# A change to a kernel

A Trainium2 kernel in raw Bass. Each change is traced through the code before it is run; then its result is given, and at the end why.

## The inputs

From the reference program:

~~~python
kernel_name = 'mk_flamingo_gated_d2_seqx_r4_61b352'
~~~

The reference program's inputs, by name, type and shape:

~~~text
x: float32 [4, 512, 512]
ctx_1024: float32 [4, 512, 256]
g_xattn: float32 [2]
g_ffn: float32 [2]
L0_xattn_Wq: float32 [128, 256]
L0_xattn_bq: float32 [128]
L0_xattn_Wk: float32 [128, 256]
L0_xattn_bk: float32 [128]
L0_ffn_pweight: float32 [512, 512, 4]
L0_ffn_nweight: float32 [512, 512, 4]
L0_ffn_exps: float32 [4]
L0_ffn_bexps: float32 [4]
L0_ffn_mask_weight: float32 [4]
L0_ffn_scale: float32 [1]
L0_ffn_pbias: float32 [512, 4]
L0_ffn_nbias: float32 [512, 4]
L0_ffn_biasscale: float32 [1]
L1_xattn_Wq: float32 [512, 2048]
L1_xattn_Wk: float32 [256, 2048]
L1_xattn_Wv: float32 [256, 2048]
L1_xattn_Wo: float32 [2048, 512]
L1_xattn_gq: float32 [128]
L1_xattn_gk: float32 [128]
L1_ffn_topk_idx: int32 [2, 256, 4]
L1_ffn_topk_weight: float32 [2, 256, 4]
L1_ffn_gate_weight: float32 [16, 352, 512]
L1_ffn_up_weight: float32 [16, 352, 512]
L1_ffn_down_weight: float32 [16, 512, 352]
~~~

## The kernel

This version passes the check below. Parts that the changes do not touch are left out, as marked.

~~~python
from contextlib import ExitStack
import concourse.bass as bass
from concourse import mybir
F32 = mybir.dt.float32
F32R = mybir.dt.float32r
I32 = mybir.dt.int32
ALU = mybir.AluOpType
ACT = mybir.ActivationFunctionType
AX_X = mybir.AxisListType.X
P = 128
B, S, D, C = 4, 512, 512, 256
NT = S // P
DT = D // P
CT = C // P
H, HD = 16, 128
NBITS = 4
E, I, TOPK = 16, 352, 4
PAIRS = NT * TOPK
NB = (NT * P * TOPK + E * (P - 1)) // P
NBW = 32
IT = -(-I // P)
HALF = I // 2
GU = 2 * DT * HALF
DN = IT * D
HW = IT * P
ITEMS = [(h, 0) for h in range(H)] + [(h, b) for h in range(H) for b in range(1, B)]
NI = len(ITEMS)
T0 = H + 4
# ... lines 29 to 34 left out
NVEC = NBIAS + NBITS * DT
def stages(text):
# ... lines 37 to 54 stand in the diff
def numbered(kinds, order):
    found, n = {}, 0
    for key in order:
        if key[0] in kinds:
            found[key] = n
# ... lines 60 to 67 stand in the diff
NORMS = [key for key in ACT_ORDER if key[0] in "df"]
LAST_TURN = {this: TURN[last[0].upper(), last[1]] for last, this in zip(NORMS, NORMS[1:])}
WIDE, _ = numbered("CE", L0_ORDER)
PROB, _ = numbered("ST", L0_ORDER)
# ... lines 72 to 75 left out
def fresh(t):
    return 0 <= t < NI and (t == 0 or ITEMS[t][0] != ITEMS[t - 1][0])
def deferred(t):
    return not (T0 <= t <= T0 + NB) and t not in (LAST[0] + 2, T0 - 1, LAST_SCORES, LAST_VALUES)
SET = [sum(fresh(s) for s in range(t + 1)) - 1 for t in range(NI)]
# ... lines 81 to 83 left out
def flamingo_kernel(nc, x, xT, ctxT, vecs, w0, bits, w1, w_gu, w_dn, topk_idx, topk_w, x0_dram, rows_dram, y_dram, out):
    x_tiles = x.rearrange("(b i p) d -> b p i d", b=B, p=P)
    out_tiles = out.rearrange("(b i p) d -> b p i d", b=B, p=P)
    with ExitStack() as ctx:
        def sb(name, shape, dt=F32):
            return ctx.enter_context(nc.sbuf_tensor(name, shape, dt))
        def sem(name):
            return ctx.enter_context(nc.semaphore(name))
        def hi_lo(name, shape):
            return [sb(f"{name}_{part}", shape, F32R) for part in ("hi", "lo")]
        def f32(ap):
            return ap.bitcast(F32)
        with nc.sbuf_tensor("x_round", [P, NT * D], F32R) as x_round:
            pass
        x_sb = sb("x_sb", [P, B, NT, D])
        with nc.sbuf_tensor("xnT_raw", [P, 2, B * DT * S], F32) as xnT_raw:
            pass
        xnT = hi_lo("xnT", [P, B, DT, S])
# ... lines 102 to 119 left out
        xn = sb("xn", [P, NT, D])
        stage = sb("stage", [P, 4, S])
        kv_raw = sb("kv_raw", [P, NT, 2 * HD])
        ident = sb("ident", [P, P])
# ... lines 124 to 132 left out
        mean_var = sb("mean_var", [P, B, NT, 2])
        var_eps = sb("var_eps", [P, NT])
        rstd = sb("rstd", [P, B, NT])
        ln_shift = sb("ln_shift", [P, B, NT])
# ... lines 137 to 150 left out
        h_row = sb("h_row", [P, HW])
# ... lines 152 to 162 left out
        idx_f, token, count, blocks, first, ends, slot_f, block_f, pos_f = (
            h_row[:, PAIRS * n:PAIRS * (n + 1)] for n in range(9))
        block_e = h_row[:, PAIRS * 9:PAIRS * 9 + NBW]
        expert_of = wo[1][:, 0:PAIRS * E].rearrange("p (c e) -> p c e", c=PAIRS)
        before = wo[1][:, PAIRS * E:PAIRS * E + P]
        every = wo[1][:, PAIRS * E + P:PAIRS * E + 2 * P]
# ... lines 169 to 172 left out
        scratch = stage[:, 3, P:P + PAIRS * E].rearrange("p (c e) -> p c e", c=PAIRS)
# ... lines 174 to 181 left out
        s_bank = [ctx.enter_context(nc.psum_tensor(f"s_bank{i}", [P, 512], F32)) for i in range(2)]
        t_bank = [ctx.enter_context(nc.psum_tensor(f"t_bank{i}", [P, 512], F32)) for i in range(2)]
# ... lines 184 to 194 stand in the diff
            return (w_bank + s_bank)[i] if t == LAST_VALUES else w_bank[i % 2]
        def energy_bank(b, i):
# ... lines 197 to 209 left out
        stats_ready, shift_ready = sem("stats_ready"), sem("shift_ready")
        split_hi, split_lo = sem("split_hi"), sem("split_lo")
        bit_tanh, bit_diff, bit_added = sem("bit_tanh"), sem("bit_diff"), sem("bit_added")
        wf_hi, wf_lo, bias_spread = sem("wf_hi"), sem("wf_lo"), sem("bias_spread")
        moments, var_ready, rstd_ready, xn_ready, turned, turned_hi, turned_lo = (
            sem("moments"), sem("var_ready"), sem("rstd_ready"), sem("xn_ready"), sem("turned"), sem("turned_hi"),
            sem("turned_lo"))
# ... lines 217 to 219 left out
        wide_mm, wide_added, bias_added = sem("wide_mm"), sem("wide_added"), sem("bias_added")
        xT_hi, xT_lo, row_gains, mean_turned = sem("xT_hi"), sem("xT_lo"), sem("row_gains"), sem("mean_turned")
        wq_hi, wq_lo, wkv_hi, wkv_lo, wo_hi, wo_lo = (
            sem("wq_hi"), sem("wq_lo"), sem("wkv_hi"), sem("wkv_lo"), sem("wo_hi"), sem("wo_lo"))
        kv_mm, kv_first, kv_second, k_squares, k_scaled, v_hi, v_lo = (
            sem("kv_mm"), sem("kv_first"), sem("kv_second"), sem("k_squares"), sem("k_scaled"), sem("v_hi"), sem("v_lo"))
        kT_mm, kT_hi, kT_lo = sem("kT_mm"), sem("kT_hi"), sem("kT_lo")
        q_mm, q_hi, q_lo, q_squared, sq_lo, q_ss_mm, q_ss_own, q_ss_out, q_scale_ready = (
            sem("q_mm"), sem("q_hi"), sem("q_lo"), sem("q_squared"), sem("sq_lo"), sem("q_ss_mm"), sem("q_ss_own"),
# ... lines 229 to 234 stand in the diff
            sem("blocks_ready"), sem("columns_ready"), sem("expert_ready"), sem("ranks_mm"), sem("place_ready"), sem("table_mm"),
            sem("table_ready"))
        rows_ready, pad_ready, a_hi, a_lo, b_hi, b_lo, d_hi, d_lo = (
            sem("rows_ready"), sem("pad_ready"), sem("a_hi"), sem("a_lo"), sem("b_hi"), sem("b_lo"), sem("d_hi"),
            sem("d_lo"))
        rows_mm, rows_hi, rows_lo, a_mm, b_mm, tanh_ready, gate_ready, h_ready, h_turned, h_hi, h_lo, d_mm, y_copied, y_added = (
            sem("rows_mm"), sem("rows_hi"), sem("rows_lo"), sem("a_mm"), sem("b_mm"), sem("tanh_ready"), sem("gate_ready"),
            sem("h_ready"), sem("h_turned"), sem("h_hi"), sem("h_lo"), sem("d_mm"), sem("y_copied"), sem("y_added"))
        def wait(eng, s, value):
            if isinstance(value, int) and value <= 0:
                return
            eng.wait_ge(s, value)
        def need(eng, s, per, t, c):
            wait(eng, s, per * t + c)
# ... lines 249 to 378 left out
        def _(pe):
            def product(dst, left, right, first=True, last=True):
                (lh, ll), (rh, rl) = left, right
                pe.matmul(dst, lh, rl, start=first, stop=False)
                pe.matmul(dst, lh, rh, start=False, stop=False)
# ... lines 384 to 399 stand in the diff
                last.then_inc(kT_mm, 1)
            def step(t):
# ... lines 402 to 408 stand in the diff
                def scores(i):
# ... lines 410 to 417 left out
                def probs(i):
                    if not score:
                        return
# ... lines 421 to 426 stand in the diff
                        last = pe.transpose(prob_bank(t, i)[:, j * P:(j + 1) * P], prob[:, i, j * P:(j + 1) * P],
                                            ident[:])
# ... lines 429 to 447 left out
                def project_out(i):
                    if not value:
# ... lines 450 to 461 stand in the diff
                        need(pe, w_added, 4, w, i if packed else i - 1)
                    product(w_bank[0][:] if packed else out_bank(t, i)[:], [a[:, i * P:(i + 1) * P] for a in oT],
                            [a[:] for a in wo]).then_inc(w_mm, 1)
                def key_value(half):
# ... lines 466 to 478 stand in the diff
                            last = product(j_bank[1 - half][:, a * 2 * HD:(a + 1) * 2 * HD],
                                           [c[:, ITEMS[t][1], cj, t0:t0 + P] for c in cT],
                                           [c[:, cj, :] for c in wkv], cj == 0, cj == CT - 1)
                    last.then_inc(kv_mm, 1)
                def query(tiles):
# ... lines 484 to 490 stand in the diff
                                       [a[:, ITEMS[t][1], dj, :] for a in xnT], dj == 0, dj == DT - 1)
                    if DT - 1 in tiles:
                        last.then_inc(q_mm, 1)
                def query_squares():
# ... lines 495 to 518 stand in the diff
                    last.then_inc(table_mm, 1)
# ... lines 520 to 555 left out
                def project_down():
# ... lines 557 to 565 left out
                    for j in range(IT):
                        here = [a[:, j * P:(j + 1) * P] for a in hT]
                        for n, (of, to, at, width) in enumerate(pieces):
                            if of == j:
                                half = n // 2
# ... lines 571 to 576 stand in the diff
                    scores(1)
# ... lines 578 to 589 left out
                if t == LAST_VALUES:
# ... lines 591 to 593 left out
                        project_out(i)
# ... lines 595 to 615 stand in the diff
                if packed:
# ... lines 617 to 627 left out
                else:
                    project_out(1)
                    key_turn()
# ... lines 631 to 638 stand in the diff
                    for i in range(NT):
# ... lines 640 to 664 left out
                elif kind in "CE":
# ... lines 666 to 673 left out
                    for j in range(DT):
# ... lines 675 to 685 stand in the diff
        def _(act):
            def copy_hi(dst, src):
                return nc.scalar.copy(dst, src)
# ... lines 689 to 696 left out
            def split_wkv(t):
                act.wait_ge(wkv_in, 16 * (SET[t] + 1))
                need(act, kv_mm, 2, t - 1, 2)
                copy_hi(wkv[0][:, :, :].rearrange("p a c -> p (a c)"), stage[:, 0, :]).then_inc(wkv_hi, 1)
            def split_wq(t):
                act.wait_ge(wq_in, 16 * (SET[t] + 1))
                need(act, q_mm, 1, t - 1, 1)
                copy_hi(wq[0][:], stage[:, 1, :]).then_inc(wq_hi, 1)
            def split_wo(t):
# ... lines 706 to 709 left out
                copy_hi(wo[0][:], stage[:, 2, :]).then_inc(wo_hi, 1)
            def step(t):
# ... lines 712 to 718 stand in the diff
                    need(act, s_max, 4, u, i + 1)
# ... lines 720 to 723 left out
                def probs_hi(i):
                    if not score:
                        return
                    need(act, p_turned, 4, u, i + 1)
                    copy_hi(probT[0][:, :, i * P:(i + 1) * P],
                            prob_bank(t, i)[:].rearrange("p (j q) -> p j q", j=4)).then_inc(p_hi, 1)
                def values_hi():
                    if not value:
# ... lines 732 to 737 stand in the diff
                    need(act, w_mm, 4, w - 1, 4)
                    copy_hi(oT[0][:, half * S // 2:(half + 1) * S // 2], value_bank(half)).then_inc(o_hi, 1)
# ... lines 740 to 747 left out
                def second_rows():
                    if not proj:
                        return
                    need(act, kv_mm, 2, t, 2)
                    nc.scalar.copy(kv_raw[:, 2:4, :],
                                   j_bank[0][:].rearrange("p (a c) -> p a c", a=2)).then_inc(kv_second, 1)
# ... lines 754 to 769 left out
                def query_hi():
                    if not proj:
                        return
                    need(act, q_mm, 1, t, 1)
                    need(act, s_mm, 4, t - 2, 4)
                    copy_hi(qT[0][:, t % 2, :], j_bank[1][:]).then_inc(q_hi, 1)
                def key_hi():
                    if not proj:
                        return
                    need(act, kT_mm, 1, t, 1)
                    nc.scalar.activation(kv[0][:, t % 2, 0, :], t_bank[0][:], ACT.Copy,
                                         scale=gain[:]).then_inc(kT_hi, 1)
# ... lines 782 to 824 left out
                def inner_hi():
# ... lines 826 to 829 left out
                    copy_hi(hT[0], w_bank[1][:, 0:HW]).then_inc(h_hi, 1)
                def key_parts():
# ... lines 832 to 842 stand in the diff
                    values_hi()
# ... lines 844 to 850 left out
                if t == LAST_VALUES:
# ... lines 852 to 857 stand in the diff
                rows_to_hi()
# ... lines 859 to 874 left out
                else:
                    softmax(0)
                    values_hi()
# ... lines 878 to 890 stand in the diff
                probs_hi(2)
# ... lines 892 to 902 left out
            for kind, b in ACT_ORDER:
# ... lines 904 to 957 left out
                elif kind in "df":
                    act.wait_ge(shift_ready, SHIFT["C" if kind == "d" else "E", b] + 1)
                    for i in range(NT):
                        if XN[kind, b]:
# ... lines 962 to 978 stand in the diff
        def _(dve):
            done = [0]
            def then_wait(ins):
                done[0] += 1
                ins.then_inc(dve_own, 1)
                dve.wait_ge(dve_own, done[0])
            def lower(dst, src, hi):
                return nc.vector.tensor_tensor(dst, src, hi, ALU.subtract)
            def statistics(b, i, n):
                wait(dve, moments, n - 3)
                nc.vector.bn_stats(stats[:, n % 4, :], x_sb[:, b, i, :]).then_inc(stats_ready, 1)
            def mean_variance(b, i, n):
                dve.wait_ge(stats_ready, n + 1)
                nc.vector.bn_aggr(mean_var[:, b, i, :], stats[:, n % 4, :]).then_inc(moments, 1)
            def batch_moments(b, first):
                for i in range(NT):
                    statistics(b, i, first + i)
                for i in range(NT):
                    mean_variance(b, i, first + i)
# ... lines 998 to 1035 left out
            def experts():
# ... lines 1037 to 1041 left out
                then_wait(nc.vector.tensor_tensor(
                    expert_of, idx_f.unsqueeze(2).to_broadcast([P, PAIRS, E]),
# ... lines 1044 to 1068 stand in the diff
                then_wait(nc.vector.tensor_scalar(block_f, block_f, -ROUND, None, ALU.add))
                then_wait(nc.vector.tensor_tensor(pos_f, slot_f, block_f, ALU.subtract))
# ... lines 1071 to 1080 left out
            def tokens_in():
                nc.vector.tensor_tensor(token_in, block_of,
                                        token.unsqueeze(2).to_broadcast([P, PAIRS, NBW]), ALU.mult).then_inc(
                                            place_ready, 1)
            def spot(i):
                c = slice(TOPK * i, TOPK * (i + 1))
                nc.vector.scalar_tensor_tensor(
                    out=place[i], in0=pos_f[:, c].unsqueeze(2).to_broadcast([P, TOPK, P]), scalar=float(P),
                    in1=column.unsqueeze(1).to_broadcast([P, TOPK, P]), op0=ALU.mult, op1=ALU.is_equal).then_inc(
                        place_ready, 1)
            def tokens():
                dve.wait_ge(table_mm, 1)
                nc.vector.tensor_copy(slot_token[:], w_bank[1][:, 0:NBW]).then_inc(table_ready, 1)
            def step(t):
# ... lines 1095 to 1101 stand in the diff
                        return
                    need(dve, s_mm, 4, u, i + 1)
                    nc.vector.tensor_reduce(neg_max[:, u % 2, i:i + 1], score_bank(t, i)[:], AX_X, ALU.max,
                                            negate=True).then_inc(own_max, 1)
# ... lines 1106 to 1140 left out
                def probs_lo(i):
                    if not score:
                        return
                    need(dve, p_hi, 4, u, i + 1)
                    hi, lo = [a[:, :, i * P:(i + 1) * P] for a in probT]
                    lower(lo, prob_bank(t, i)[:].rearrange("p (j q) -> p j q", j=4), f32(hi)).then_inc(p_lo, 1)
# ... lines 1147 to 1176 left out
                def query_lo():
                    if not proj:
                        return
                    need(dve, q_hi, 1, t, 1)
                    lower(qT[1][:, t % 2, :], j_bank[1][:], f32(qT[0][:, t % 2, :])).then_inc(q_lo, 1)
# ... lines 1182 to 1194 left out
                def copy_y():
                    if not down:
                        return
                    dve.wait_ge(d_mm, b)
                    wait(dve, y_out, 16 * (b - 1))
                    nc.vector.tensor_copy(y_row, w_bank[0][:]).then_inc(y_copied, 1)
# ... lines 1201 to 1214 left out
                def inner_lo():
                    if not up:
# ... lines 1217 to 1222 stand in the diff
                    n = TOPK * combine + k
# ... lines 1224 to 1230 left out
                    nc.vector.scalar_tensor_tensor(out=here, in0=taken(combine, k), scalar=pair_w[:, n:n + 1],
                                                   in1=here, op0=ALU.mult, op1=ALU.add).then_inc(y_added, 1)
# ... lines 1233 to 1238 stand in the diff
                    maximum(0)
# ... lines 1240 to 1275 left out
                else:
                    squares_out()
                    maximum(0)
                    maximum(1)
# ... lines 1280 to 1310 stand in the diff
                    inner(0)
# ... lines 1312 to 1328 left out
                else:
# ... lines 1330 to 1345 stand in the diff
                    query_lo()
# ... lines 1347 to 1354 left out
            for kind, b in DVE_ORDER:
# ... lines 1356 to 1394 left out
                elif kind in "CE":
# ... lines 1396 to 1403 left out
                    else:
                        dve.wait_ge(bias_added, NT * b + i + 1)
# ... lines 1406 to 1411 stand in the diff
                        mean_variance(b, i - 1, moment - 1)
                    if i == NT - 1:
                        mean_variance(b, i, moment)
                elif kind == "G":
# ... lines 1416 to 1423 left out
                    else:
                        dve.wait_ge(bit_added, b)
# ... lines 1426 to 1431 stand in the diff
                    step(b)
# ... lines 1433 to 1435 left out
        def _(pool):
            def lower(dst, src, hi):
                return nc.gpsimd.tensor_tensor(dst, src, hi, ALU.subtract)
            def inverse_deviations(n, b):
                pool.wait_ge(moments, NT * (n + 1))
                wait(pool, rstd_ready, n)
                nc.gpsimd.tensor_tensor(var_eps[:], mean_var[:, b, :, 1], eps[:], ALU.add).then_inc(var_ready, 1)
                pool.wait_ge(var_ready, n + 1)
                nc.gpsimd.tensor_tensor(rstd[:, b, :], var_eps[:], minus_half[:], ALU.pow).then_inc(
                    rstd_ready, 1)
# ... lines 1446 to 1449 left out
            def lower_wkv(t):
                lower_weights([a[:, :, :].rearrange("p a c -> p (a c)") for a in wkv], 0, SET[t], wkv_hi, wkv_lo)
            def lower_wq(t):
                lower_weights([a[:] for a in wq], 1, SET[t], wq_hi, wq_lo)
# ... lines 1454 to 1460 left out
            def step(t):
# ... lines 1462 to 1518 left out
                def squares_lo():
                    if not proj:
# ... lines 1521 to 1544 stand in the diff
                    take_rows(0)
# ... lines 1546 to 1555 stand in the diff
                                   channel_multiplier=1, allow_small_or_imprecise_dtypes=True).then_inc(
# ... lines 1557 to 1591 left out
                elif kind == "G":
                    at = 2 * (b % 2)
                    pool.wait_ge(bit_tanh, b + 1)
                    nc.gpsimd.tensor_tensor(stage[:, at, :], stage[:, at, :], stage[:, at + 1, :],
                                            ALU.subtract).then_inc(bit_diff, 1)
# ... lines 1597 to 1602 stand in the diff
                step(t)
# ... lines 1604 to 1618 left out
    w0 = np.stack([a[n].T.reshape(CT, P, P).transpose(1, 0, 2) for n in ("L0_xattn_Wq", "L0_xattn_Wk")], axis=1)
# ... lines 1620 to 1627 left out
    down = np.zeros((E, IT * P, D), a["L1_ffn_down_weight"].dtype)
# ... lines 1629 to 1644 left out
    x0 = nc.dram_tensor("x0", (S, D), F32, kind="Internal").ap()
# ... lines 1646 to 1648 left out
~~~

## The check

Each version is built for the chip and then run in the instruction-level simulator with its race detector on. The run must end, and the outputs must be finite and agree with the reference within bounds. A version can fail by a data race, a semaphore race, a deadlock, NaN or inf, wrong values, a read of memory that it has not written, or a refusal by the build. The simulator fills memory that was never written with NaN and refuses most reads of bytes that still belong to an earlier tile. The race detector takes semaphore waits and drains, with what follows from them, as order. Queue order serves between TensorE's matmuls and transposes, except in the row-tile case below; on another engine it does not order a compute instruction's write after an earlier compute instruction's read, whatever the distance. It also counts as data races, when nothing orders them, two engines on one PSUM bank and 32-partition quadrant, reads included; two matmuls from different row tiles of one tiling mode into one bank and quadrant; and two Pool instructions in which different Q7 cores both read or both write the same 16 partitions, the cores being counted from each operand's start partition. A wait on an engine's compute instruction covers its earlier compute instructions. Most reads of SBUF or PSUM bytes last written under another tensor's name are refused, padding included.

## Change 1, to the kernel above

~~~diff
--- before.py
+++ after.py
@@ -37,18 +37,19 @@
     return [(word[0], int(word[1:])) for word in text.split()]
 L0_ORDER = stages("""
     Q0 R0 S0 T0 Q1 P0 S1 C0 C1 T1 C2 C3 P1 Q2 C4 C5 S2 C6 T2 C7 Q3 P2 D0 C8 C9 S3 C10 T3 C11 P3 D1 C12 C13 C14 C15
-    E0 E1 E2 E3 D2 E4 E5 E6 E7 D3 E8 E9 F1 E10 E11 F0 E12 E13 F2 E14 E15 X0 x0 F3 X1""")
+    E0 E1 E2 E3 D2 E4 E5 E6 E7 D3 E8 E9 r0 F0 E10 E11 k0 E12 E13
+    q0 x0 E14 E15 X1""")
 ACT_ORDER = stages("""
     K0 K1 K2 Q0 G0 R0 K3 S0 T0 A0 Q1 A1 P0 A2 A3 S1 K4 A4 A5 G1 T1 P1 K5 A6 Q2 A7 G2 d0 A8 G3 S2 A9 G4 W0 G5 A10 T2
-    G6 G7 P2 Q3 A11 A12 A13 G8 W1 d1 G9 G10 S3 D0 G11 T3 G12 W2 P3 G13 A14 G14 G15 A15 W3 D1 d2 D2 d3 D3 f1 F1 f0 F0
-    H0 f2 F2 X0 f3 x0 F3 z0 X1""")
+    G6 G7 P2 Q3 A11 A12 A13 G8 W1 d1 G9 G10 S3 D0 G11 T3 G12 W2 P3 G13 A14 G14 G15 A15 W3 D1 d2 D2 H0 d3 D3 f0 F0
+    k0 q0 z0 x0 X1""")
 DVE_ORDER = stages("""
     Y0 K0 K1 K2 Z0 Q0 R0 S0 G0 T0 m0 Q1 P0 S1 m1 C0 C1 T1 C2 C3 P1 G1 Q2 m2 G2 S2 C4 G3 C5 T2 G4 C6 G5 C7 G6 P2 G7
-    Q3 m3 G8 C8 S3 G9 C9 G10 T3 G11 D0 P3 G12 C10 G13 C11 G14 C12 G15 C13 C14 C15 E0 E1 D1 E2 E3 D2 E4 E5 E6 E7 D3
-    E8 E9 F1 E10 E11 F0 E12 E13 F2 E14 E15 X0 F3 x0 X1""")
+    Q3 m3 G8 C8 S3 G9 C9 G10 T3 G11 D0 P3 G12 C10 G13 C11 G14 C12 G15 C13 C14 C15 E0 E1 D1 E2 E3 D2 E4 E5 a0 E6 E7 D3
+    E8 E9 F0 b0 E10 b1 E11 b2 E12 x0 E13 q0 E14 E15 k0 M0 X1""")
 POOL_ORDER = stages("""
     G0 K3 A0 A1 A2 m0 K4 A3 A4 m1 A5 G1 C0 G2 K5 A6 m2 G3 A7 G4 W0 A8 G5 A9 G6 A10 G7 C1 G8 W1 G9 A11 G10 A12 G11
-    A13 G12 W2 G13 A14 G14 m3 G15 A15 W3 C2 B0 B1 C3 B2 E0 B3 E1 E2 H0 E3 X0 X1""")
+    A13 G12 W2 G13 A14 G14 m3 G15 A15 W3 C2 B0 B1 C3 I0 B2 E0 B3 H0 E1 E2 k0 w0 q0 v0 E3 X1""")
 LOAD_ORDER = stages("""
     c0 c1 g0 c2 x0 t0 x1 c3 t1 g1 c4 g2 x2 g3 t2 g4 g5 g6 g7 g8 t3 g9 x3 g10 g11 g12 g13 g14 g15""")
 NBIT_CHUNKS = DT * NBITS
@@ -60,8 +61,8 @@
             n += 1 if key[0] in "RCE" else NT if key[0] in "PDFdfm" else NT // 2
     return found, n
 TURN, TURNS = numbered("DFPR", L0_ORDER)
-EARLY_TURNS, _ = numbered("DFPR", L0_ORDER[:L0_ORDER.index(("X", 0))])
-EARLY = max(n + (1 if key[0] == "R" else NT) for key, n in EARLY_TURNS.items())
+LATE = {4 + n: key for n, key in enumerate((b, i) for b in range(1, B) for i in range(NT))}
+LATE_HEAD = min(LATE)
 XN, XNS = numbered("df", ACT_ORDER)
 MOMENTS, NMOMENTS = numbered("mCE", DVE_ORDER)
 SHIFT = {key: n for n, key in enumerate(key for key in POOL_ORDER if key[0] in "CE")}
@@ -184,11 +185,18 @@
         w_bank = [ctx.enter_context(nc.psum_tensor(f"w_bank{i}", [P, 512], F32)) for i in range(2)]
         j_bank = [ctx.enter_context(nc.psum_tensor(f"j_bank{i}", [P, 512], F32)) for i in range(2)]
         def turn_bank(n):
-            return (t_bank + j_bank)[n % 4] if n < EARLY else (s_bank + t_bank[1:] + j_bank[:1])[(n - EARLY) % 4]
+            return (t_bank + j_bank)[n % 4]
         def score_bank(t, i):
             return (s_bank[0], s_bank[1], j_bank[1], s_bank[0])[i] if t == LAST_SCORES else s_bank[i % 2]
         def prob_bank(t, i):
+            if t == 1:
+                return (t_bank[1], w_bank[0], w_bank[1], t_bank[1])[i]
             return (t_bank[1], t_bank[0], s_bank[1], j_bank[1])[i] if t == LAST_SCORES else t_bank[P_BANK[i]]
+        def late_tile(part, t):
+            b, i = LATE[t]
+            return xnT[part][:, b, :, i * P:(i + 1) * P]
+        def late_row(t):
+            return xn[:, 2 + (t - LATE_HEAD) % 2, :]
         def value_bank(half):
             return (j_bank[0], t_bank[0])[half][:, 0:S // 2]
         def out_bank(t, i):
@@ -229,6 +237,8 @@
             sem("q_ss_out"), sem("q_scale_ready"))
         s_mm, s_max, p_exp, p_turned, p_hi, p_lo = (
             sem("s_mm"), sem("s_max"), sem("p_exp"), sem("p_turned"), sem("p_hi"), sem("p_lo"))
+        late_normed, late_turned, late_hi, late_lo = (
+            sem("late_normed"), sem("late_turned"), sem("late_hi"), sem("late_lo"))
         pv_mm, o_hi, o_lo, w_mm, w_added = sem("pv_mm"), sem("o_hi"), sem("o_lo"), sem("w_mm"), sem("w_added")
         k_own, own_max, own_inv = sem("k_own"), sem("own_max"), sem("own_inv")
         blocks_ready, columns_ready, expert_ready, ranks_mm, place_ready, table_mm, table_ready = (
@@ -384,16 +394,27 @@
                 return pe.matmul(dst, ll, rh, start=False, stop=last)
             def turn(n, tile, ready, count):
                 pe.wait_ge(ready, count)
-                wait(pe, turned_lo, n - 3 if n < EARLY or n - 4 >= EARLY else 0)
-                if n == EARLY + 3:
-                    pe.wait_ge(kv_second, 1)
+                wait(pe, turned_lo, n - 3)
                 for j in range(4):
                     last = pe.transpose(turn_bank(n)[:, j * P:(j + 1) * P], tile[:, j * P:(j + 1) * P], ident[:])
                 last.then_inc(turned, 1)
+            def ranks():
+                pe.wait_ge(expert_ready, 1)
+                oh = expert_of.rearrange("p c e -> p (c e)")
+                pe.matmul(s_bank[0][:, 0:PAIRS * E], before, oh, start=True, stop=False)
+                for c in range(PAIRS - 1):
+                    last = pe.matmul(
+                        s_bank[0][:, (c + 1) * E:PAIRS * E].rearrange("p (c e) -> p c e", e=E), every,
+                        expert_of[:, c:c + 1, :].to_broadcast([P, PAIRS - 1 - c, E]), start=False,
+                        stop=c == PAIRS - 2)
+                last.then_inc(ranks_mm, 1)
+                pe.matmul(s_bank[1][:, 0:PAIRS * E], every, oh, start=True, stop=True).then_inc(ranks_mm, 1)
             pe.wait_ge(ident_ready, 2)
             def turn_keys(t):
                 need(pe, k_scaled, 1, t, 1)
-                if t:
+                if t == 1:
+                    need(pe, q_ss_out, 1, 0, 1)
+                elif t:
                     need(pe, p_lo, 4, t - 1, 2)
                 for j in range(NT):
                     last = pe.transpose(t_bank[0][:, j * P:(j + 1) * P], kv_raw[:, j, 0:HD], ident[:])
@@ -402,7 +423,7 @@
                 u, w, b = t - 1, t - 2, t - T0
                 proj, score, value = t < NI, 0 <= u < NI, w >= 0
                 up, down = 0 <= b < NB, 0 < b <= NB
-                packed = up or down
+                packed = up
                 def key_turn():
                     if 0 < t < NI:
                         turn_keys(t)
@@ -421,6 +442,8 @@
                     need(pe, p_exp, 4, u, i + 1)
                     if i == 1:
                         need(pe, q_ss_out, 1, u, 1)
+                    elif t == 1:
+                        need(pe, p_lo, 4, u, (0, None, 0, 1)[i])
                     elif t != LAST_SCORES:
                         need(pe, p_lo, 4, u, (0, None, 1, 3)[i])
                     for j in range(4):
@@ -450,12 +473,17 @@
                         return
                     if t == LAST_VALUES and i == 2:
                         need(pe, o_lo, 1, w, 2)
+                    if t in LATE and i == 1:
+                        pe.wait_ge(late_lo, t - LATE_HEAD + 1)
                     if i == 0:
-                        need(pe, o_lo, 1, w, 1)
-                        pe.wait_ge(wo_lo, SET[w] + 1)
+                        if not proj:
+                            need(pe, o_lo, 1, w, 1)
+                        if fresh(w):
+                            pe.wait_ge(wo_lo, SET[w] + 1)
                         if w == 0:
                             pe.wait_ge(table_ready, 1)
-                        wait(pe, y_copied, min(b, NB))
+                        if down:
+                            pe.wait_ge(y_copied, b)
                     if t == LAST_VALUES:
                         need(pe, w_added, 4, w, 0)
                     else:
@@ -466,13 +494,13 @@
                     if not proj:
                         return
                     if half == 0:
-                        pe.wait_ge(wkv_lo, SET[t] + 1)
-                        need(pe, q_lo, 1, u, 1)
+                        if fresh(t):
+                            pe.wait_ge(wkv_lo, SET[t] + 1)
                         need(pe, q_squared, 2, u, 2)
+                    elif value:
+                        need(pe, o_lo, 1, w, 1)
                     else:
                         need(pe, kv_second, 1, u, 1)
-                        if value:
-                            need(pe, o_lo, 1, w, 1)
                     for a in range(2):
                         t0 = (2 * half + a) * P
                         for cj in range(CT):
@@ -484,7 +512,8 @@
                     if not proj:
                         return
                     if 0 in tiles:
-                        pe.wait_ge(wq_lo, SET[t] + 1)
+                        if fresh(t):
+                            pe.wait_ge(wq_lo, SET[t] + 1)
                         need(pe, kv_first, 1, t, 1)
                     for dj in tiles:
                         last = product(j_bank[1][:], [a[:, dj * HD:(dj + 1) * HD] for a in wq],
@@ -495,24 +524,12 @@
                     if not score:
                         return
                     need(pe, sq_lo, 1, u, 1)
-                    need(pe, kT_lo, 1, u, 1)
                     every_row = ones[:, 0:1].to_broadcast([P, P])
                     pe.matmul(t_bank[0][:], every_row, sqs[0][:], start=True, stop=False)
                     pe.matmul(t_bank[0][:], every_row, sqs[1][:], start=False, stop=True).then_inc(q_ss_mm, 1)
-                def ranks():
-                    pe.wait_ge(expert_ready, 1)
-                    pe.wait_ge(wide_added, 2 * NT * B)
-                    oh = expert_of.rearrange("p c e -> p (c e)")
-                    pe.matmul(w_bank[0][:, 0:PAIRS * E], before, oh, start=True, stop=False)
-                    for c in range(PAIRS - 1):
-                        last = pe.matmul(
-                            w_bank[0][:, (c + 1) * E:PAIRS * E].rearrange("p (c e) -> p c e", e=E), every,
-                            expert_of[:, c:c + 1, :].to_broadcast([P, PAIRS - 1 - c, E]), start=False,
-                            stop=c == PAIRS - 2)
-                    last.then_inc(ranks_mm, 1)
-                    pe.matmul(w_bank[1][:, 0:PAIRS * E], every, oh, start=True, stop=True).then_inc(ranks_mm, 1)
                 def table():
                     pe.wait_ge(place_ready, 1 + NT)
+                    need(pe, p_lo, 4, 0, 4)
                     for c in range(PAIRS):
                         last = pe.matmul(w_bank[1][:, 0:NBW], place[c // TOPK][:, c % TOPK, :],
                                          token_in[:, c, :], start=c == 0, stop=c == PAIRS - 1)
@@ -571,6 +588,36 @@
                                 last = product(w_bank[0][:, to:to + width], here,
                                                [a[:, half, at:at + width] for a in (hi, lo)], j == 0, j == IT - 1)
                     last.then_inc(d_mm, 1)
+                def late_turn():
+                    if t not in LATE:
+                        return
+                    pe.wait_ge(late_normed, t - LATE_HEAD + 1)
+                    need(pe, w_added, 4, w, 0)
+                    for j in range(DT):
+                        last = pe.transpose(w_bank[1][:, j * P:(j + 1) * P], late_row(t)[:, j * P:(j + 1) * P], ident[:])
+                    last.then_inc(late_turned, 1)
+                def key_values():
+                    key_value(0)
+                    key_value(1)
+                def whole_query():
+                    query(range(DT))
+                if t == 0:
+                    return key_values, whole_query
+                if t == 1:
+                    key_value(0)
+                    scores(0)
+                    scores(1)
+                    query_squares()
+                    key_value(1)
+                    query(range(DT))
+                    probs(0)
+                    scores(2)
+                    scores(3)
+                    probs(1)
+                    key_turn()
+                    probs(2)
+                    probs(3)
+                    return
                 if t == LAST_SCORES:
                     scores(0)
                     query_squares()
@@ -595,21 +642,22 @@
                     return
                 scores(0)
                 scores(1)
-                if not packed:
+                if not (up and down):
                     query_squares()
                 turn_rows()
                 project_down()
-                if packed:
+                if up and down:
                     query_squares()
                 values()
+                if t == 2:
+                    table()
                 key_value(0)
                 gate_up(0)
                 probs(0)
                 scores(2)
                 key_value(1)
-                if t == 0:
-                    ranks()
                 project_out(0)
+                late_turn()
                 scores(3)
                 probs(1)
                 query((0, 1))
@@ -631,8 +679,6 @@
                     probs(3)
                     project_out(2)
                     project_out(3)
-                if t == 1:
-                    table()
             pe.wait_ge(const_ready, 2)
             for kind, b in L0_ORDER:
                 if kind in "DF":
@@ -675,11 +721,17 @@
                         last = product(w_bank[n % 2][:], [t[:, b, j, i * P:(i + 1) * P] for t in xnT],
                                        [t[:, j, :] for t in right], j == 0, j == DT - 1)
                     last.then_inc(wide_mm, 1)
+                elif kind == "r":
+                    ranks()
+                elif kind == "k":
+                    pe.wait_ge(turned_lo, TURNS)
+                    step(0)[0]()
+                elif kind == "q":
+                    step(0)[1]()
+                elif kind == "x":
+                    turn_keys(0)
                 elif kind == "X":
-                    pe.wait_ge(turned_lo, EARLY if b == 0 else TURNS)
                     step(b)
-                elif kind == "x":
-                    turn_keys(b)
             for t in range(2, NI + 2):
                 step(t)
         @block.scalar
@@ -712,7 +764,7 @@
                 u, w, b = t - 1, t - 2, t - T0
                 proj, score, value = t < NI, 0 <= u < NI, w >= 0
                 up, down = 0 <= b < NB, 0 < b <= NB
-                packed = up or down
+                packed = up
                 def softmax(i):
                     if not score:
                         return
@@ -732,6 +784,8 @@
                         return
                     need(act, pv_mm, 1, w, 1)
                     need(act, w_mm, 4, w - 1, 4)
+                    if w == 0:
+                        act.wait_ge(table_mm, 1)
                     copy_hi(oT[0][:], j_bank[0][:]).then_inc(o_hi, 1)
                 def last_values_hi(half):
                     need(act, pv_mm, 1, w, 1 + half)
@@ -832,11 +886,26 @@
                     first_rows()
                     second_rows()
                     key_squares()
-                def key_query_parts():
+                    split_wkv(1)
+                def query_parts():
                     query_hi()
-                    key_hi()
+                    split_wq(1)
+                def late_norm():
+                    if t not in LATE:
+                        return
+                    b, i = LATE[t]
+                    act.wait_ge(shift_ready, SHIFT["E", b] + 1)
+                    act.wait_ge(blocks_ready, 1)
+                    wait(act, late_turned, t - LATE_HEAD - 1)
+                    nc.scalar.activation(late_row(t), x_sb[:, b, i, :], ACT.Identity, bias=ln_shift[:, b, i:i + 1],
+                                         scale=rstd[:, b, i:i + 1]).then_inc(late_normed, 1)
+                def late_copy():
+                    if t not in LATE:
+                        return
+                    act.wait_ge(late_turned, t - LATE_HEAD + 1)
+                    copy_hi(late_tile(0, t), w_bank[1][:].rearrange("p (j q) -> p j q", j=4)).then_inc(late_hi, 1)
                 if t == 0:
-                    return key_parts, key_query_parts, query_squares
+                    return key_parts, query_parts, query_squares, key_hi
                 if t == LAST_SCORES:
                     softmax(0)
                     softmax(1)
@@ -852,6 +921,23 @@
                     last_values_hi(0)
                     last_values_hi(1)
                     return
+                if t == 1:
+                    first_rows()
+                    second_rows()
+                    key_squares()
+                    softmax(0)
+                    softmax(1)
+                    query_hi()
+                    probs_hi(0)
+                    softmax(2)
+                    softmax(3)
+                    key_hi()
+                    probs_hi(1)
+                    probs_hi(2)
+                    query_squares()
+                    probs_hi(3)
+                    return
+                late_norm()
                 if fresh(t):
                     split_wkv(t)
                 gate_up_hi(0)
@@ -878,13 +964,14 @@
                     softmax(1)
                     if fresh(w):
                         split_wo(w)
-                    if t and fresh(t):
+                    if fresh(t):
                         split_wq(t)
                     first_rows()
                     probs_hi(0)
                     second_rows()
                     key_squares()
                     softmax(2)
+                    late_copy()
                     softmax(3)
                 probs_hi(1)
                 down_hi()
@@ -962,17 +1049,19 @@
                             act.wait_ge(turned, LAST_TURN[kind, b] + i + 1)
                         nc.scalar.activation(xn[:, i, :], x_sb[:, b, i, :], ACT.Identity, bias=ln_shift[:, b, i:i + 1],
                                              scale=rstd[:, b, i:i + 1]).then_inc(xn_ready, 1)
-                elif kind == "X":
-                    if b == 0:
-                        act.wait_ge(bias_added, NT * B)
-                        act.wait_ge(wf_lo, DT)
-                        step(0)[0]()
-                    else:
-                        step(b)
-                elif kind == "x":
+                elif kind == "k":
+                    act.wait_ge(bias_added, NT * B)
+                    act.wait_ge(wf_lo, DT)
+                    step(0)[0]()
+                elif kind == "q":
                     step(0)[1]()
                 elif kind == "z":
                     step(0)[2]()
+                elif kind == "x":
+                    act.wait_ge(wide_mm, 2 * NT * B)
+                    step(0)[3]()
+                elif kind == "X":
+                    step(b)
             for t in range(2, NI + 2):
                 step(t)
         @block.vector
@@ -1044,25 +1133,28 @@
                     column[:, 0:E].unsqueeze(1).to_broadcast([P, PAIRS, E]), ALU.is_equal))
                 nc.vector.tensor_scalar(pair_w[:], topw[:].rearrange("p i k -> p (i k)"), tanh_g[:, 3:4], 0.5,
                                         ALU.mult, ALU.mult).then_inc(expert_ready, 1)
-            def slots():
+            def slots(part):
                 by_pair = column[:, 0:E].unsqueeze(1).to_broadcast([P, E, E])
                 by_row = column[:, 0:E].unsqueeze(2).to_broadcast([P, E, E])
-                dve.wait_ge(ranks_mm, 2)
-                then_wait(nc.vector.tensor_reduce(
-                    count, w_bank[1][:, 0:PAIRS * E].rearrange("p (c e) -> p e c", c=PAIRS), AX_X, ALU.add))
-                then_wait(nc.vector.scalar_tensor_tensor(
-                    out=scratch, in0=count[:].unsqueeze(2).to_broadcast([P, E, E]), scalar=1.0 / P, in1=by_pair,
-                    op0=ALU.mult, op1=ALU.is_gt))
-                then_wait(nc.vector.tensor_reduce(blocks, scratch, AX_X, ALU.add))
-                then_wait(nc.vector.tensor_tensor(scratch, by_row, by_pair, ALU.is_gt))
-                then_wait(nc.vector.tensor_tensor(scratch, scratch, blocks.unsqueeze(1).to_broadcast([P, E, E]),
-                                                  ALU.mult))
-                then_wait(nc.vector.tensor_reduce(first, scratch, AX_X, ALU.add))
-                then_wait(nc.vector.scalar_tensor_tensor(
-                    out=scratch, in0=w_bank[0][:, 0:PAIRS * E].rearrange("p (c e) -> p c e", c=PAIRS), scalar=1.0 / P,
-                    in1=first[:].unsqueeze(1).to_broadcast([P, PAIRS, E]), op0=ALU.mult, op1=ALU.add))
-                then_wait(nc.vector.tensor_tensor(scratch, scratch, f32(expert_of), ALU.mult))
-                then_wait(nc.vector.tensor_reduce(slot_f, scratch, AX_X, ALU.add))
+                if part == 0:
+                    dve.wait_ge(ranks_mm, 2)
+                    then_wait(nc.vector.tensor_reduce(
+                        count, s_bank[1][:, 0:PAIRS * E].rearrange("p (c e) -> p e c", c=PAIRS), AX_X, ALU.add))
+                    then_wait(nc.vector.scalar_tensor_tensor(
+                        out=scratch, in0=count[:].unsqueeze(2).to_broadcast([P, E, E]), scalar=1.0 / P, in1=by_pair,
+                        op0=ALU.mult, op1=ALU.is_gt))
+                    then_wait(nc.vector.tensor_reduce(blocks, scratch, AX_X, ALU.add))
+                elif part == 1:
+                    then_wait(nc.vector.tensor_tensor(scratch, by_row, by_pair, ALU.is_gt))
+                    then_wait(nc.vector.tensor_tensor(scratch, scratch, blocks.unsqueeze(1).to_broadcast([P, E, E]),
+                                                      ALU.mult))
+                    then_wait(nc.vector.tensor_reduce(first, scratch, AX_X, ALU.add))
+                else:
+                    then_wait(nc.vector.scalar_tensor_tensor(
+                        out=scratch, in0=s_bank[0][:, 0:PAIRS * E].rearrange("p (c e) -> p c e", c=PAIRS), scalar=1.0 / P,
+                        in1=first[:].unsqueeze(1).to_broadcast([P, PAIRS, E]), op0=ALU.mult, op1=ALU.add))
+                    then_wait(nc.vector.tensor_tensor(scratch, scratch, f32(expert_of), ALU.mult))
+                    then_wait(nc.vector.tensor_reduce(slot_f, scratch, AX_X, ALU.add))
             def places():
                 then_wait(nc.vector.tensor_scalar(block_f, slot_f, 0.5 / P - 0.5, None, ALU.add))
                 then_wait(nc.vector.tensor_scalar(block_f, block_f, ROUND, None, ALU.add))
@@ -1095,7 +1187,7 @@
                 u, w, b = t - 1, t - 2, t - T0
                 proj, score, value = t < NI, 0 <= u < NI, w >= 0
                 up, down = 0 <= b < NB, 0 < b <= NB
-                packed = up or down
+                packed = up
                 combine = b - NB - 3
                 def maximum(i):
                     if not score:
@@ -1217,6 +1309,10 @@
                         return
                     dve.wait_ge(h_hi, b + 1)
                     lower(hT[1], w_bank[1][:, 0:HW], f32(hT[0])).then_inc(h_lo, 1)
+                def normalised(i):
+                    here = x_sb[:, 0, i, :]
+                    nc.vector.tensor_scalar(here, here, mean_var[:, 0, i, 0:1], rstd[:, 0, i:i + 1],
+                                            ALU.subtract, ALU.mult).then_inc(rows_ready, 1)
                 def take(k):
                     if not 0 <= combine < NT:
                         return
@@ -1233,6 +1329,40 @@
                 def last_squares_lo():
                     need(dve, q_squared, 2, t, 2)
                     lower(sqs[1][:], squares(t), f32(sqs[0][:])).then_inc(sq_lo, 1)
+                def late_lower():
+                    if t not in LATE:
+                        return
+                    dve.wait_ge(late_hi, t - LATE_HEAD + 1)
+                    lower(late_tile(1, t), w_bank[1][:].rearrange("p (j q) -> p j q", j=4),
+                          f32(late_tile(0, t))).then_inc(late_lo, 1)
+                def key_values_lo():
+                    key_lo()
+                    values_rows()
+                if t == 0:
+                    return query_lo, key_values_lo
+                if t == 1:
+                    squares_out()
+                    maximum(0)
+                    maximum(1)
+                    shift(0)
+                    shift(1)
+                    tokens_in()
+                    spot(0)
+                    spot(1)
+                    maximum(2)
+                    shift(2)
+                    maximum(3)
+                    shift(3)
+                    probs_lo(0)
+                    values_rows()
+                    query_lo()
+                    probs_lo(1)
+                    key_lo()
+                    probs_lo(2)
+                    probs_lo(3)
+                    spot(2)
+                    spot(3)
+                    return
                 if t == LAST_SCORES:
                     squares_out()
                     inverses()
@@ -1280,31 +1410,26 @@
                     shift(0)
                     shift(1)
                     inverses()
-                if t == 0:
-                    experts()
-                if t == 1:
-                    tokens_in()
-                    spot(0)
-                    spot(1)
+                    copy_y()
                 if t == 2:
                     tokens()
                 if t == 3:
                     block_experts()
                 if t == T0 - 2:
                     dve.wait_ge(w_added, 4 * (LAST[0] + 1))
-                    batch_moments(0, NMOMENTS)
+                    statistics(0, 0, NMOMENTS)
                 if t == T0 - 1:
                     dve.wait_ge(x0_out, 16)
                     dve.wait_ge(rstd_ready, NMOMENTS // NT + 1)
-                    for i in range(NT):
-                        here = x_sb[:, 0, i, :]
-                        nc.vector.tensor_scalar(here, here, mean_var[:, 0, i, 0:1], rstd[:, 0, i:i + 1],
-                                                ALU.subtract, ALU.mult).then_inc(rows_ready, 1)
-                    nc.vector.memset(h_row[:, I:], 0.0).then_inc(pad_ready, 1)
+                    normalised(0)
+                    normalised(1)
                 take(0)
                 take(1)
                 if not packed:
                     values_lo()
+                if t == T0 - 1:
+                    normalised(2)
+                    normalised(3)
                 if deferred(t - 1):
                     add_before(3)
                 if packed:
@@ -1330,16 +1455,21 @@
                     probs_lo(0)
                     maximum(2)
                     shift(2)
+                    if t == T0 - 2:
+                        statistics(0, 1, NMOMENTS + 1)
+                    if t == T0 - 1:
+                        nc.vector.memset(h_row[:, I:], 0.0).then_inc(pad_ready, 1)
                     take(2)
                     values_rows()
-                    if t == 0:
-                        slots()
                     add(0)
                     maximum(3)
                     shift(3)
-                    if t == 1:
-                        spot(2)
-                        spot(3)
+                    late_lower()
+                    if t == T0 - 2:
+                        statistics(0, 2, NMOMENTS + 2)
+                        statistics(0, 3, NMOMENTS + 3)
+                        for i in range(NT):
+                            mean_variance(0, i, NMOMENTS + i)
                     take(3)
                     probs_lo(1)
                     probs_lo(2)
@@ -1406,6 +1536,8 @@
                         nc.vector.scalar_tensor_tensor(
                             out=here, in0=w_bank[n % 2][:], scalar=row_shift[:, b, i:i + 1], in1=here,
                             op0=ALU.subtract, op1=ALU.add).then_inc(wide_added, 1)
+                    if (kind, b, i) == ("E", B - 1, NT - 1):
+                        continue
                     dve.wait_ge(wide_added, n + 1)
                     statistics(b, i, moment)
                     if i:
@@ -1426,6 +1558,20 @@
                         nc.vector.scalar_tensor_tensor(out=bit_acc, in0=stage[:, 2 * (b % 2), :],
                                                        scalar=bit_w[:, n:n + 1], in1=bit_acc, op0=ALU.mult,
                                                        op1=ALU.add).then_inc(bit_added, 1)
+                elif kind == "a":
+                    experts()
+                elif kind == "b":
+                    slots(b)
+                elif kind == "M":
+                    moment = MOMENTS["E", NT * B - 1]
+                    dve.wait_ge(wide_added, 2 * NT * B)
+                    statistics(B - 1, NT - 1, moment)
+                    mean_variance(B - 1, NT - 2, moment - 1)
+                    mean_variance(B - 1, NT - 1, moment)
+                elif kind == "q":
+                    step(0)[0]()
+                elif kind == "k":
+                    step(0)[1]()
                 elif kind == "x":
                     places()
                 elif kind == "X":
@@ -1521,24 +1667,23 @@
                         return
                     need(pool, q_squared, 2, t, 2)
                     lower(sqs[1][:], squares(t), f32(sqs[0][:])).then_inc(sq_lo, 1)
-                if t and fresh(t):
+                if t == 0:
+                    return scale_keys, squares_lo, values_lo
+                if t > 1 and fresh(t):
                     lower_wkv(t)
                 if up:
                     take_rows(b + 1)
                 query_scale()
-                if t == T0 - 2:
-                    inverse_deviations(NMOMENTS // NT, 0)
+                take_y(0)
+                take_y(1)
                 if fresh(w):
                     lower_wo(w)
-                if t and fresh(t):
+                if t > 1 and fresh(t):
                     lower_wq(t)
-                take_y(0)
-                take_y(1)
                 gate_up_lo()
                 scale_keys()
                 take_y(2)
                 values_lo()
-                take_y(3)
                 if t == T0 - 1:
                     pool.wait_ge(table_ready, 1)
                     pool.wait_ge(rows_out, 16)
@@ -1546,10 +1691,15 @@
                 down_lo()
                 if t != NI - 1:
                     squares_lo()
+                take_y(3)
+                if t == T0 - 2:
+                    inverse_deviations(NMOMENTS // NT, 0)
             for kind, b in POOL_ORDER:
                 if kind == "H":
                     lower_wkv(0)
                     lower_wq(0)
+                elif kind == "I":
+                    pool.wait_ge(bit_added, NBIT_CHUNKS)
                     nc.gpsimd.iota(column, pattern=[[1, P]], base=0, channel_multiplier=0,
                                    allow_small_or_imprecise_dtypes=True).then_inc(columns_ready, 1)
                     nc.gpsimd.iota(token.rearrange("p (i k) -> p i k", i=NT), pattern=[[P, NT], [0, TOPK]], base=0,
@@ -1597,6 +1747,15 @@
                 elif kind == "W":
                     pool.wait_ge(wf_hi, b + 1)
                     lower(wf[1][:, b, :], bit_acc, f32(wf[0][:, b, :])).then_inc(wf_lo, 1)
+                elif kind == "k":
+                    step(0)[0]()
+                elif kind == "w":
+                    lower_wkv(1)
+                    lower_wq(1)
+                elif kind == "q":
+                    step(0)[1]()
+                elif kind == "v":
+                    step(0)[2]()
                 elif kind == "X":
                     step(b)
             for t in range(2, NI + 2):
~~~

### Trace

1. Hunks in order.
- Orders: F1..F3 leave. PE gets r0, k0, q0, x0 between the E products; DVE gets a0, b0..b2, q0, k0, M0; Pool gets I0, k0, w0, q0, v0.
- EARLY goes; LATE = {4..15} maps to (b,i), b=1..3. turn_bank always rotates four banks; step 1 probs use t_bank[1], w_bank[0], w_bank[1], t_bank[1].
- Four late_* semaphores. ranks moves to s_bank. turn_keys(1) waits q_ss_out. packed = up.
- PE: weaker waits in project_out, key_value, query, query_squares; table moves to t=2; late_turn is added; step 1 is custom.
- ACT: values_hi waits table_mm, split_wkv(1)/split_wq(1) go into step 0, late_norm and late_copy are added.
- DVE: slots split in three, normalised, late_lower, custom step 1, batch-0 statistics spread over t=18, M0.
- Pool: I0 waits bit_added, take_y and inverse_deviations move, and lower_wkv(1)/lower_wq(1) become w0.

2. Turn banks. `wait(pe, turned_lo, n - 3)` with four banks: turn n needs turn n-4 lowered, which is value n-3. Key products at PE k0 write j_bank after `turned_lo, TURNS`, so F0's readers are finished.

3. Does ranks at r0 hang or collide? expert_ready comes from DVE a0, after E5. PE stands after E9, and DVE a0 does not need E10. Pool I0 follows C3, which needs only DVE's C moments. B2 and B3 come after I0. DVE E waits `bias_added, NT * b + i + 1` and ACT k0 waits for 16, which fits B as the bias additions; their body is left out. B2 needs nothing of DVE E8, and Pool E0 needs E0..E3. No cycle appears. I0 also comes after all C products, since C3 waits on their moments.

4. s_bank reuse: DVE reads s_bank[1] in b0 and s_bank[0] in b2. Step 1 scores(0) needs the split query, and q_lo comes from DVE q0, after b2 in order. A wait on it covers b0 and b2. The scores wait lines are left out, but they must wait for that operand.

5. Startup chain. PE k0 needs wkv_lo (Pool H0, fed by ACT H0 after D2). ACT k0: kv_mm reaches 2, then split_wkv(1) asks wkv_in 32 and kv_mm 2. PE q0 asks wq_lo and kv_first 1. ACT q0: q_mm 1. Pool w0 waits wkv_hi 2 and wq_hi 2, from ACT k0 and q0. PE x0 needs k_scaled from Pool k0, which is ahead of w0. PE then runs E14 and E15; ACT x0 waits wide_mm 32. DVE k0, after E15, gets kT_hi; Pool v0, then Pool E3, need DVE k0 and M0. Every wait points backward.

6. M0: E15 skips its statistics. At E14 variance 13 is taken; M0 waits wide_added 32 (16 C + 16 E), takes statistic 15, then variances 14 and 15. The moment count stays 48, so Pool E3's threshold is met.

7. key_value(0) lost `need(pe, q_lo, 1, u, 1)`, and DVE query_lo reads j_bank[1]. For t>=2 scores precede it. At t=1 it comes first, with only q_squared 2. Is that enough? The ACT square body is left out. The kept q_squared wait guards j_bank[1], so squares read that bank, and a race-free ACT read beside DVE's needs q_lo first. That is plausible order but not printed; it remains the weakest link.

8. query_squares lost kT_lo while writing t_bank[0]. In step 1, in ordinary steps and at LAST_SCORES, scores(0) comes before it and uses the split keys of u. The key read is therefore ordered.

9. Step 1 banks. probs(1) and probs(2) write w_bank[0] and w_bank[1], last read by DVE for E14/E15. They need p_exp 2 and 3, through s_max from DVE after M0; covered. probs(3) reuses t_bank[1] with p_lo 1. turn_keys(1) reuses t_bank[0] with q_ss_out 1. Step 2 probs(0) waits p_lo 4.

10. Step 1 deadlock check. ACT second_rows needs kv_mm 4; PE reaches it after scores(0), scores(1), query_squares, the last on sq_lo from Pool q0. DVE squares_out sees q_ss_mm 1. ACT query_hi needs q_mm 2, before probs(0) on PE. ACT key_hi needs key_turn, after probs(1), whose p_exp 2 is already set. DVE probs_lo(1) follows query_lo; ACT probs_hi(1) follows key_hi. All are served.

11. Table at t=2 writes w_bank[1] after p_lo 4 and place_ready 5 (1 + 4 spots). project_out(0) waits table_ready, so project_out(1) cannot overwrite it early. ACT values_hi waits table_mm, issued after values.

12. Late tiles. At t=4 late_norm writes xn row 2, at t=5 row 3, at t=6 row 2 after late_turned 1. late_turn writes w_bank[1] after w_added 4w, meaning the old project_out(3) is added; DVE issues that deferred add early. ACT copies, DVE lowers on late_hi, and project_out(1) waits late_lo. At t=15 the twelfth tile (3,3) is made; query(16) uses batch 1. x_sb of batches 1..3 changes only from w=16 at t=18. The old xnT readers, E products, finished under wide_mm 32.
 ACT late_copy stands before softmax(3), while PE late_turn stands before scores(3); besides its own waits on late_normed and w_added it needs what PE issues before it, such as values, key_value(1), project_out(0). No cycle. Other users of xn rows 2,3 lie in omitted lines; the blocks_ready wait speaks to one.

13. packed = up changes one step: T0+NB = 20+31 = 51. There project_down writes w_bank[0], DVE copy_y runs in the plain branch, and project_out(0) waits y_copied 31. project_out(1) takes w_bank[1], whose hT reader finished before project_down. deferred(51) is false and deferred(50) is false, so both fourth adds stay in their steps. For later t the dropped y_copied wait is already satisfied.

14. kv_second removed from key_value(1) when value holds: j_bank[0] is first rewritten by values, whose result o_lo is waited. Since values already wrote j_bank[0] before that wait in the passing order, its own omitted waits guard the earlier read.

15. t=18 and 19. w_added 64 is reached at t=17 since deferred(17) is false. Statistics 48..51: the last waits moments 48. Pool's inverse_deviations(12,0) waits 52, met by DVE at t=18; DVE t=19 waits rstd_ready 13, from Pool's end of 18. rows_ready still counts four; Pool's rows_out wait needs only DVE's values_lo and normalised(2), (3), which need nothing later on Pool. The memset covers h_row columns 352 up, clear of the tables ending at 176.

16. Non-fresh items skip weight waits only where SET is unchanged, so thresholds were met before.

17. Weighing: no printed line yields a certain fault. The riskiest access is step 1's key_value(0) into j_bank[1]; `need(pe, q_squared, 2, u, 2)` closes it, provided ACT squares follow q_lo. Next is hidden aliasing of qT, sqs and xn rows. The forecast is a pass, a data race being the main alternative.

Verdict before the run: it passes the check (chance of passing: 73 in 100).

### Result

The version passed the check.

## Why change 1 passed

A near version failed with a data race:

~~~text
RaceCondition: Single-core race (core 0)
WRITE(oT_hi) without proper synchronization with prior op READ(oT_hi) which is PE instruction #776, but this WRITE is only synchronized with PE instructions through #775.
Prior Instruction I-2215 :  PE Matmult wait:S[p_lo]>=4 out=[dt.float32@w_bank1_set:[[512, 128], [1, 32]]] in=[dt.float32r@routes_set+1536:[[2048, 128], [1, 32]], dt.float32r@oT_hi_set:[[512, 128], [1, 128]]] start_tensor_calc=True stop_tensor_calc=False tile_size=(128, 128) tile_position=(0, 0) 
Current Instruction I-12100 : ACT TensorCopy wait:S[pv_mm]>=1 out=[dt.float32r@oT_hi_set:[[512, 128], [1, 512]]] in=[dt.float32@j_bank0_set:[[512, 128], [1, 512]]]  update:S[o_hi]++1
~~~

From that version to this one:

~~~diff
--- before.py
+++ after.py
@@ -785,4 +785,6 @@
                     need(act, pv_mm, 1, w, 1)
                     need(act, w_mm, 4, w - 1, 4)
+                    if w == 0:
+                        act.wait_ge(table_mm, 1)
                     copy_hi(oT[0][:], j_bank[0][:]).then_inc(o_hi, 1)
                 def last_values_hi(half):
~~~

The easiest place to break is the first write of `oT[0]` at t=2. Change 1 moves `table()` from the end of step 1 to a point after `values()` in step 2. The message shows a table matmul reading `oT_hi`: output `w_bank1`, 32 columns, wait `p_lo>=4`. So some `place` operands lie in those bytes.

In `values_hi` at w=0, `need(act, w_mm, 4, w - 1, 4)` asks for 0, and `wait` returns without waiting. `need(act, pv_mm, 1, w, 1)` covers `values()` and what PE issued before it. Before the change that took in `table()`. Now it does not. The near version's message says exactly this: the ACT write is ordered through PE instruction #775, and the read is #776.

The passing version adds `if w == 0:` with `act.wait_ge(table_mm, 1)`. The increment sits on the last table matmul, and by the check's rule a wait on it covers the earlier ones. Later items need no such wait, since the table is built once.

The deciding rule comes from the check and the message: engines are ordered only by semaphore waits and drains, with what follows from them. The skill's architecture page agrees that engines run in parallel and that unsynchronized access to the same memory is a real hazard. Harm from the near version on a chip is likely but not run.

The trace in hindsight. The forecast was right. Step 11 decided it in passing, with "ACT values_hi waits table_mm, issued after values", but never said what the wait protects: `place` bytes in `oT_hi`. Step 17 named `key_value(0)` into `j_bank[1]` as the riskiest access instead.



Step 7 rested on a guess about the left-out squares body, step 14 on the left-out waits of `values()`, step 4 on the left-out wait lines of `scores`, and step 12 on unseen users of the `xn` rows. The clean run shows no fault there under the simulator, which also settles the deadlock doubts of steps 5 and 10 there. Where `place` lies is not printed before the message.

To carry over. When a block of matmuls moves past the instruction whose semaphore a later writer waits on, list the block's input operands with their aliases. Then check that each first writer of those bytes waits on the block's own semaphore, or on an increment that follows from it, above all where a counted wait comes to 0 on the first trip.
